# A change to a kernel

A Trainium2 kernel in Tile for eight cores. Each change is traced through the code before it is run; then its result is given, and at the end why.

## The inputs

From the reference program:

~~~python
kernel_name = 'mk_seq_preln_d1_jaxref_r4_5b733f'
~~~

The reference program's inputs, by name, type and shape, before any split over the cores:

~~~text
L0_attn_x: bfloat16 [1, 4096, 256]
L0_attn_w_qkv: bfloat16 [256, 768]
L0_attn_w_out: bfloat16 [256, 256]
L0_ffn_Wg: bfloat16 [8, 256, 256]
L0_ffn_Wu: bfloat16 [8, 256, 256]
L0_ffn_Wd: bfloat16 [8, 256, 256]
L0_ffn_Wr: bfloat16 [256, 8]
L0_ffn_temperature: bfloat16 [1]
~~~

## The kernel

This version passes the check below.

~~~python
import math
import numpy as np
import ml_dtypes
from concourse import bass, mybir
from concourse.libnrt import PhysicalAddress, get_fabric, logical_to_physical_core_id
A = mybir.AluOpType
F = mybir.ActivationFunctionType
X = mybir.AxisListType.X
BF = mybir.dt.bfloat16
F32 = mybir.dt.float32
POOL = mybir.EngineType.Pool
SP = mybir.EngineType.SP
NCORE = 8
TOK = 512
NT = 4
D = 256
H = 16
HD = 16
NE = 8
LOWER = 0.5 - math.log(4.0 / 3.0)
UPPER = 0.5
CENTER = 1.0 / math.e
M = HD + 1
def input_shard_spec():
    return {"L0_attn_x": (None, ("core_a", "core_b", "hbm"), None)}
def _tables():
    half = HD // 2
    inv = (1.0 / 10000.0 ** (np.arange(half, dtype=np.float32) / half)).astype(np.float32)
    fr = np.arange(NCORE * TOK, dtype=np.float32)[:, None] * inv[None, :]
    scale = float(HD ** (-0.25))
    cos = np.cos(fr) * scale
    sin = np.sin(fr) * scale
    cs = np.concatenate([cos, cos, -sin, sin], axis=1)
    cs = cs.reshape(NCORE, NT, 128, 32).transpose(0, 2, 1, 3).reshape(NCORE, 128, NT * 32)
    sel = np.zeros((NCORE, 128, NCORE), np.float32)
    for r in range(NCORE):
        sel[r, :, :r] = 1.0
    percore = np.concatenate([cs, sel], axis=2).astype(ml_dtypes.bfloat16)
    p = np.arange(128)
    ident = np.eye(128)
    caus = (p[:, None] <= p[None, :]) * 1.0
    block = (p[:, None] // HD == np.arange(8 * M)[None, :] // M) * 1.0
    neg = np.where(p[:, None] > p[None, :], -1e30, 0.0)
    cst = np.concatenate([ident, caus, neg, block], axis=1).astype(ml_dtypes.bfloat16)
    par = np.stack([(p // 16) % 2 == 0, (p // 16) % 2 == 1], axis=1)
    tri = np.broadcast_to((np.arange(8)[None, :] < np.arange(8)[:, None]).reshape(1, 64), (128, 64))
    f32c = np.concatenate([par, tri], axis=1).astype(np.float32)
    return percore, cst, f32c
def _zip(*gens):
    gens = [[g, n] for g, n in gens]
    while gens:
        for item in list(gens):
            for _ in range(item[1]):
                try:
                    next(item[0])
                except StopIteration:
                    gens.remove(item)
                    break
def _run(g):
    for _ in g:
        pass
def kernel(tc, ins, outs):
    nc = tc.nc
    V, S, P, T = nc.vector, nc.scalar, nc.gpsimd, nc.tensor
    x_d, out_d = ins["L0_attn_x"], outs[0]
    percore, cst_np, f32_np = _tables()
    t_pc = nc.inline_tensor(percore, name="t_percore")
    t_cst = nc.inline_tensor(cst_np, name="t_cst")
    t_f32 = nc.inline_tensor(f32_np, name="t_f32")
    wsc = nc.dram_tensor("wsc", [2, NE, 256], BF)
    G8 = [list(range(8))]
    with (
        tc.sbuf_pool(name="sb", bufs=1) as sb,
        tc.sbuf_pool(name="wk", bufs=3) as wk,
        tc.psum_pool(name="mm", bufs=4) as mm,
        tc.psum_pool(name="ac", bufs=4) as ac,
    ):
        S.preload_act_table_set("natural_log_exp_and_others")
        xs = sb.tile([128, NT, D], BF, name="xs")
        x_v = x_d[0].rearrange("(c p) d -> p c d", p=128)
        for h in range(2):
            nc.sync.dma_start(out=xs[:, 2 * h : 2 * h + 2], in_=x_v[:, 2 * h : 2 * h + 2])
        cst = sb.tile([128, 3 * 128 + 8 * M], BF, name="cst")
        nc.scalar.dma_start(out=cst[:], in_=t_cst[:, :])
        wqkv = sb.tile([128, 2, 768], BF, name="wqkv")
        nc.scalar.dma_start(out=wqkv[:], in_=ins["L0_attn_w_qkv"].rearrange("(k p) f -> p k f", p=128))
        pid = nc.scalar.partition_id()
        pc = sb.tile([128, NT * 32 + 8], BF, name="pc")
        nc.scalar.dma_start(out=pc[:], in_=t_pc[bass.ds(pid, 1)].rearrange("o p f -> p (o f)"))
        f32c = sb.tile([128, 66], F32, name="f32c")
        nc.sync.dma_start(out=f32c[:], in_=t_f32[:, :])
        wout = sb.tile([128, 2, D], BF, name="wout")
        nc.sync.dma_start(out=wout[:], in_=ins["L0_attn_w_out"].rearrange("(k p) f -> p k f", p=128))
        wr = sb.tile([128, 2, NE], BF, name="wr")
        nc.sync.dma_start(out=wr[:], in_=ins["L0_ffn_Wr"].rearrange("(k p) f -> p k f", p=128))
        tmp_d = ins["L0_ffn_temperature"]
        temp = sb.tile([128, 1], BF, name="temp")
        nc.sync.dma_start(out=temp[:], in_=tmp_d[:].unsqueeze(0).broadcast_to([128, 1]))
        wg = sb.tile([128, NE, 2, 256], BF, name="wg")
        wu = sb.tile([128, NE, 2, 256], BF, name="wu")
        wd = sb.tile([128, NE, 2, 256], BF, name="wd")
        for t, n, s in ((wg, "L0_ffn_Wg", 0), (wu, "L0_ffn_Wu", 0), (wg, "L0_ffn_Wg", 4), (wu, "L0_ffn_Wu", 4)):
            for e in range(s, s + 4, 2):
                nc.sync.dma_start(out=t[:, e : e + 2], in_=ins[n][e : e + 2].rearrange("e (k p) f -> p e k f", p=128))
        for e in range(0, NE, 2):
            nc.sync.dma_start(
                out=wd[:, e : e + 2], in_=ins["L0_ffn_Wd"][e : e + 2].rearrange("e (k p) f -> p e k f", p=128)
            )
        ident = cst[:, 0:128]
        caus = cst[:, 128:256]
        neg = cst[:, 256:384]
        block = cst[:, 384 : 384 + 8 * M]
        par = f32c[:, 0:2]
        tri = f32c[:, 2:66]
        sel = pc[:, NT * 32 : NT * 32 + 8]
        pcv = pc[:, 0 : NT * 32].rearrange("p (c f) -> p c f", f=32)
        wz = sb.tile([128, 512], BF, name="wz")
        V.memset(wz[:], 0.0)
        warm = mm.tile([128, 512], F32, name="warm", tag="mm")
        for _ in range(10):
            T.matmul(warm[:], wz[:, 0:128], wz[:], start=True, stop=True)
        vext = sb.tile([128, NT, H, M], BF, name="vext")
        V.memset(vext[:], 1.0)
        mhalf = sb.tile([128, 2], F32, name="mhalf")
        V.memset(mhalf[:], -0.5)
        eps = sb.tile([128, 1], F32, name="eps")
        V.memset(eps[:], 1e-5)
        xnT = sb.tile([128, 2, TOK], BF, name="xnT")
        kf = sb.tile([128, NT, 256], BF, name="kf")
        qf = sb.tile([128, NT, 256], BF, name="qf")
        qT = sb.tile([128, 2, TOK], BF, name="qT")
        kTm = sb.tile([128, 2, 2, TOK], BF, name="kTm")
        kvl = sb.tile([128, NT, 2, 8 * M], BF, name="kvl")
        tot = sb.tile([128, 2, 8 * M], F32, name="tot")
        cmp_ = sb.tile([128, 2 * M], F32, name="cmp")
        every = sb.tile([128, 8, 2 * M], F32, name="every")
        kvg = sb.tile([128, 2, 8 * M], BF, name="kvg")
        attnT = sb.tile([128, 2, TOK], BF, name="attnT")
        x2 = sb.tile([128, NT, D], F32, name="x2")
        xn2T = sb.tile([128, 2, TOK], BF, name="xn2T")
        lg = sb.tile([128, NT, NE], F32, name="lg")
        hs = sb.tile([128, NE, 2, TOK], BF, name="hs")
        xo = sb.tile([128, NT, D], BF, name="xo")
        wT = sb.tile([NE, 2, 256], BF, name="wT")
        wbc = sb.tile([128, 2, NE, 256], BF, name="wbc")
        gath = sb.tile([128, NT, NCORE, D], BF, name="gath")
        rt_ = sb.tile([128, 1], F32, name="rtmp")
        def hsl(h):
            return slice(h * 256, (h + 1) * 256)
        def csl(c):
            return slice(c * 128, (c + 1) * 128)
        mv1 = sb.tile([128, NT, 2], F32, name="mv1")
        rs1 = sb.tile([128, NT], F32, name="rs1")
        def ln1_stats(c):
            st = wk.tile([128, 6], F32, name="st", bufs=4)
            V.bn_stats(out=st[:], in_=xs[:, c])
            return st
        def ln1_aggr(c, st):
            V.bn_aggr(out=mv1[:, c], in_=st[:])
        def ln1_rstd(h):
            hc = slice(2 * h, 2 * h + 2)
            S.activation(out=rs1[:, hc], in_=mv1[:, hc, 1], func=F.Ln, bias=eps[:])
            S.activation(out=rs1[:, hc], in_=rs1[:, hc], func=F.Exp, scale=-0.5)
        def ln1_norm(c):
            xn = wk.tile([128, D], BF, name="xn", bufs=4)
            V.tensor_scalar(
                out=xn[:], in0=xs[:, c], scalar1=mv1[:, c, 0:1], scalar2=rs1[:, c : c + 1],
                op0=A.subtract, op1=A.mult,
            )
            return xn
        def xt(h, xns):
            tp = mm.tile([128, 2, 2, 128], BF, name="tp", tag="mm")
            for i in range(2):
                for k in range(2):
                    T.transpose(tp[:, k, i], xns[i][:, k * 128 : (k + 1) * 128], ident)
            return tp
        def xt_evac(h, tp, copy):
            copy(out=xnT[:, :, hsl(h)], in_=tp[:].rearrange("p k c t -> p k (c t)"))
        def proj(h, col, name):
            ps = mm.tile([128, 2, 256], F32, name=name, tag="mm")
            for i in range(2):
                for k in range(2):
                    T.matmul(
                        ps[:, i], xnT[:, k, csl(2 * h + i)], wqkv[:, k, col : col + 256],
                        start=(i == 0 and k == 0), stop=k == 1, skip_group_check=True,
                    )
            return ps
        def raw_evac(ps, nm):
            raw = wk.tile([128, 2, 256], BF, name="raw" + nm)
            S.copy(raw[:], ps[:])
            return raw
        def rope_m1(raw, h, nm, eng):
            m1 = wk.tile([128, 2, 256], BF, name="m1" + nm)
            eng.tensor_tensor(
                out=m1[:].rearrange("p c (h j) -> p c h j", j=16),
                in0=raw[:].rearrange("p c (h j) -> p c h j", j=16),
                in1=pcv[:, 2 * h : 2 * h + 2, 0:16].unsqueeze(2).broadcast_to([128, 2, 16, 16]),
                op=A.mult,
            )
            return m1
        def rope_m2(raw, h, nm):
            m2 = wk.tile([128, 2, 256], BF, name="m2" + nm)
            for i in range(2):
                V.tensor_tensor(
                    out=m2[:, i].rearrange("p (h s j) -> p h s j", s=2, j=8),
                    in0=raw[:, i].rearrange("p (h s j) -> p h s j", s=2, j=8)[:, :, ::-1, :],
                    in1=pcv[:, 2 * h + i, 16:32]
                    .rearrange("p (s j) -> p s j", s=2)
                    .unsqueeze(1)
                    .broadcast_to([128, 16, 2, 8]),
                    op=A.mult,
                )
            return m2
        def rope_add(m1, m2, nm):
            xr = wk.tile([128, 2, 256], BF, name="xr" + nm)
            V.tensor_tensor(out=xr[:], in0=m1[:], in1=m2[:], op=A.add)
            return xr
        def rope_exp(xr, nm):
            ex = wk.tile([128, 2, 256], BF, name="ex" + nm)
            S.activation(out=ex[:], in_=xr[:], func=F.Exp)
            return ex
        def elu_p1(xr):
            V.tensor_scalar(out=xr[:], in0=xr[:], scalar1=1.0, scalar2=None, op0=A.add)
        def elu(xr, ex, dst):
            V.tensor_scalar(out=ex[:], in0=ex[:], scalar1=1.0, scalar2=None, op0=A.min)
            V.tensor_tensor(out=dst, in0=xr[:], in1=ex[:], op=A.max)
        def vevac(ps, h):
            S.copy(vext[:, 2 * h : 2 * h + 2, :, 0:16], ps[:].rearrange("p c (h m) -> p c h m", m=16))
        blk2 = block.unsqueeze(1).broadcast_to([128, 2, 8 * M])
        def state(c, kvs, last):
            for hf in range(2):
                T.matmul(
                    kvs[:, hf], kf[:, c, hf * 128 : (hf + 1) * 128],
                    vext[:, c, hf * 8 : hf * 8 + 8].rearrange("p h m -> p (h m)"),
                    start=(c == 0 and hf == 0), stop=c == last, skip_group_check=True,
                )
        def prefix(c, kvs):
            V.tensor_tensor(out=kvl[:, c], in0=kvs[:], in1=blk2, op=A.mult)
        def total(kvs):
            V.tensor_tensor(out=tot[:], in0=kvs[:], in1=blk2, op=A.mult)
            V.tensor_reduce(
                out=cmp_[:].rearrange("p (a m) -> p a m", m=M),
                in_=tot[:].rearrange("p a (h m) -> p a m h", m=M),
                axis=X,
                op=A.add,
            )
        def recv():
            esel = sb.tile([128, 8, 2 * M], F32, name="esel")
            pre = sb.tile([128, 2 * M], F32, name="pre")
            V.tensor_tensor(
                out=esel[:], in0=every[:], in1=sel.unsqueeze(2).broadcast_to([128, 8, 2 * M]), op=A.mult
            )
            V.tensor_reduce(out=pre[:], in_=esel[:].rearrange("p r f -> p f r"), axis=X, op=A.add)
            return V.tensor_tensor(
                out=kvg[:].rearrange("p a (h m) -> p a h m", m=M),
                in0=pre[:].rearrange("p (a m) -> p a m", m=M).unsqueeze(2).broadcast_to([128, 2, 8, M]),
                in1=block.rearrange("p (h m) -> p h m", m=M).unsqueeze(1).broadcast_to([128, 2, 8, M]),
                op=A.mult,
            )
        def tr4(src, h, nm, pool=mm, tag="mm"):
            tp = pool.tile([128, 2, 2, 128], BF, name=nm, tag=tag)
            for k in range(2):
                for i in range(2):
                    T.transpose(tp[:, k, i], src[:, 2 * h + i, k * 128 : (k + 1) * 128], ident)
            return tp[:].rearrange("p k c t -> p k (c t)")
        def kt_evac(h, tp, e):
            S.activation(out=kTm[:, e, :, hsl(h)], in_=tp, func=F.Copy, scale=par[:, e : e + 1])
        def qt_evac(h, tp):
            S.copy(qT[:, :, hsl(h)], tp)
        def smat(c):
            at = wk.tile([128, 4, 4, 128], BF, name="at", bufs=2)
            sps = [mm.tile([128, 4, 128], F32, name="sp", tag="mm") for _ in range(4)]
            n4 = neg.unsqueeze(1).broadcast_to([128, 4, 128])
            for j in range(2):
                T.matmul(sps[j][:], ident, n4, start=True, stop=False, skip_group_check=True)
            for hf in range(2):
                for e in range(2):
                    for j in range(4):
                        pr = slice(32 * j, 32 * j + 32)
                        T.matmul(
                            sps[j][:, hf * 2 + e], kTm[pr, e, hf, csl(c)], qT[pr, hf, csl(c)],
                            start=(j >= 2 and hf == 0 and e == 0), stop=(hf == 1 and e == 1), skip_group_check=True,
                        )
            return at, sps
        def smask(at, sps):
            for j in (2, 3):
                V.tensor_tensor(
                    out=at[:, j], in0=sps[j][:], in1=caus.unsqueeze(1).broadcast_to([128, 4, 128]), op=A.mult
                )
            for j in (0, 1):
                S.activation(out=at[:, j], in_=sps[j][:], func=F.Relu)
        def avmat(c, at):
            av = ac.tile([128, H, M], F32, name="av", tag="ac")
            first = True
            for j in (2, 0, 3, 1):
                for hf in range(2):
                    for e in range(2):
                        h = hf * 8 + j * 2 + e
                        T.matmul(
                            av[:, h], at[:, j, hf * 2 + e], vext[:, c, h],
                            start=first, stop=False, skip_group_check=True,
                        )
                        first = False
            if c:
                inter(c, av, kvl[:, c])
            return av
        def inter(c, av, kv, last=False):
            for hf in range(2):
                T.matmul(
                    av[:, hf * 8 : hf * 8 + 8].rearrange("p h m -> p (h m)"), qT[:, hf, csl(c)], kv[:, hf],
                    start=False, stop=last, skip_group_check=True,
                )
        def norm(c, av):
            dn = wk.tile([128, H], F32, name="dn")
            V.tensor_scalar(out=dn[:], in0=av[:, :, 16], scalar1=1e-6, scalar2=None, op0=A.max)
            V.reciprocal(out=dn[:], in_=dn[:])
            a = wk.tile([128, H, HD], BF, name="attn")
            V.tensor_tensor(
                out=a[:], in0=av[:, :, 0:16], in1=dn[:].unsqueeze(2).broadcast_to([128, H, HD]), op=A.mult
            )
            return a[:].rearrange("p h m -> p (h m)")
        def att_t(c, a):
            tp = mm.tile([128, 2, 128], BF, name="tpa", tag="mm")
            for k in range(2):
                T.transpose(tp[:, k], a[:, k * 128 : (k + 1) * 128], ident)
            S.copy(attnT[:, :, csl(c)], tp[:])
        def oproj(c):
            po = mm.tile([128, D], F32, name="po", tag="mm")
            for hf in range(2):
                T.matmul(po[:], attnT[:, hf, csl(c)], wout[:, hf], start=hf == 0, stop=hf == 1)
            return po
        mv2 = sb.tile([128, NT, 2], F32, name="mv2")
        rs2 = sb.tile([128, NT], F32, name="rs2")
        def resid(c, po):
            V.tensor_tensor(out=x2[:, c], in0=po[:], in1=xs[:, c], op=A.add)
            st = wk.tile([128, 6], F32, name="st2")
            V.bn_stats(out=st[:], in_=x2[:, c])
            V.bn_aggr(out=mv2[:, c], in_=st[:])
            V.tensor_scalar(out=rs2[:, c : c + 1], in0=mv2[:, c, 1:2], scalar1=1e-5, scalar2=None, op0=A.add)
            P.tensor_tensor(out=rs2[:, c : c + 1], in0=rs2[:, c : c + 1], in1=mhalf[:, 0:1], op=A.pow)
        def ln2(c, tp):
            xn2 = wk.tile([128, D], BF, name="xn2")
            V.tensor_scalar(
                out=xn2[:], in0=x2[:, c], scalar1=mv2[:, c, 0:1], scalar2=rs2[:, c : c + 1],
                op0=A.subtract, op1=A.mult,
            )
            for k in range(2):
                T.transpose(tp[:, k, c % 2], xn2[:, k * 128 : (k + 1) * 128], ident)
        def ln2_evac(h, tp):
            S.copy(xn2T[:, :, hsl(h)], tp[:].rearrange("p k c t -> p k (c t)"))
        def logits(h):
            pl = ac.tile([128, 2, NE], F32, name="pl", tag="ac")
            for i in range(2):
                for k in range(2):
                    T.matmul(
                        pl[:, i], xn2T[:, k, csl(2 * h + i)], wr[:, k],
                        start=(i == 0 and k == 0), stop=k == 1, skip_group_check=True,
                    )
            V.tensor_scalar(
                out=lg[:, 2 * h : 2 * h + 2], in0=pl[:], scalar1=rt_[:], scalar2=0.5, op0=A.mult, op1=A.mult
            )
        def gu(h, e):
            g = mm.tile([128, 2, 256], F32, name="g", tag="mm")
            u = mm.tile([128, 2, 256], F32, name="u", tag="mm")
            for t, w in ((g, wg), (u, wu)):
                for i in range(2):
                    for k in range(2):
                        T.matmul(
                            t[:, i], w[:, e, k, i * 128 : (i + 1) * 128], xn2T[:, k, hsl(h)],
                            start=(i == 0 and k == 0), stop=k == 1, skip_group_check=True,
                        )
            sg = wk.tile([128, 2, 256], BF, name="sg")
            S.activation(out=sg[:], in_=g[:], func=F.Silu)
            V.tensor_tensor(out=hs[:, e, :, hsl(h)], in0=u[:], in1=sg[:], op=A.mult)
        def gus(h, es):
            for e in es:
                gu(h, e)
                yield
        def wmul(h, es):
            for e in es:
                V.tensor_tensor(
                    out=hs[:, e, :, hsl(h)], in0=hs[:, e, :, hsl(h)],
                    in1=wbc[:, h, e].unsqueeze(1).broadcast_to([128, 2, 256]), op=A.mult,
                )
                yield
        def rt(name, dt=F32):
            return sb.tile([128, NT, NE], dt, name=name)
        def router():
            inh, d0, d1, w0, zz, fb, th = (rt(n) for n in ("inh", "d0", "d1", "w0", "zz", "fb", "th"))
            t, t2, rk, wb = rt("eta"), rt("etb"), rt("rk"), rt("wb", BF)
            u = sb.tile([128, 2, NT, NE], F32, name="eu")
            pw = sb.tile([128, NT, NE, NE], F32, name="pw")
            pe = sb.tile([128, NT, NE, NE], F32, name="pe")
            s1 = sb.tile([128, NT], F32, name="s1")
            s2 = sb.tile([128, NT], F32, name="s2")
            S.activation(out=th[:], in_=lg[:], func=F.Tanh)
            P.tensor_scalar(out=inh[:], in0=th[:], scalar1=0.5, scalar2=0.5, op0=A.mult, op1=A.add)
            P.tensor_scalar(out=d0[:], in0=inh[:], scalar1=CENTER, scalar2=None, op0=A.subtract)
            yield
            S.activation(out=d1[:], in_=d0[:], func=F.Abs)
            S.activation(out=t[:], in_=d1[:], func=F.Tanh, scale=-5.0)
            S.activation(out=t2[:], in_=d1[:], func=F.Tanh, scale=-0.5 / 0.3)
            P.tensor_scalar(out=u[:, 0], in0=t[:], scalar1=-1.0, scalar2=1.0, op0=A.mult, op1=A.add)
            P.tensor_scalar(out=u[:, 1], in0=t2[:], scalar1=-1.0, scalar2=1.0, op0=A.mult, op1=A.add)
            V.tensor_scalar(out=zz[:], in0=inh[:], scalar1=LOWER, scalar2=None, op0=A.is_ge)
            V.scalar_tensor_tensor(out=zz[:], in0=inh[:], scalar=UPPER, in1=zz[:], op0=A.is_le, op1=A.mult)
            yield
            dj = d1[:].unsqueeze(2).broadcast_to([128, NT, NE, NE])
            de = d1[:].unsqueeze(3).broadcast_to([128, NT, NE, NE])
            trib = tri.rearrange("p (e j) -> p e j", j=8).unsqueeze(1).broadcast_to([128, NT, NE, NE])
            V.tensor_tensor(out=pe[:], in0=dj, in1=de, op=A.is_equal)
            P.tensor_tensor(out=pe[:], in0=pe[:], in1=trib, op=A.mult)
            yield
            V.tensor_tensor(out=pw[:], in0=dj, in1=de, op=A.is_lt)
            P.tensor_tensor(out=pw[:], in0=pw[:], in1=pe[:], op=A.add)
            yield
            V.reciprocal(out=u[:], in_=u[:])
            yield
            V.scalar_tensor_tensor(out=w0[:], in0=t[:], scalar=1.0, in1=u[:, 0], op0=A.add, op1=A.mult)
            V.scalar_tensor_tensor(out=fb[:], in0=t2[:], scalar=1.0, in1=u[:, 1], op0=A.add, op1=A.mult)
            V.tensor_tensor(out=w0[:], in0=w0[:], in1=zz[:], op=A.mult)
            V.tensor_reduce(out=s1[:], in_=w0[:], axis=X, op=A.add)
            yield
            V.tensor_reduce(out=rk[:], in_=pw[:], axis=X, op=A.add)
            V.scalar_tensor_tensor(out=fb[:], in0=rk[:], scalar=1.5, in1=fb[:], op0=A.is_lt, op1=A.mult)
            yield
            V.tensor_scalar(out=s1[:], in0=s1[:], scalar1=1e-8, scalar2=None, op0=A.is_lt)
            P.tensor_tensor(out=fb[:], in0=fb[:], in1=s1[:].unsqueeze(2).broadcast_to([128, NT, NE]), op=A.mult)
            P.tensor_tensor(out=w0[:], in0=w0[:], in1=fb[:], op=A.add)
            yield
            V.tensor_reduce(out=s2[:], in_=w0[:], axis=X, op=A.add)
            V.tensor_scalar(out=s2[:], in0=s2[:], scalar1=1e-8, scalar2=None, op0=A.max)
            V.reciprocal(out=s2[:], in_=s2[:])
            V.tensor_tensor(out=wb[:], in0=w0[:], in1=s2[:].unsqueeze(2).broadcast_to([128, NT, NE]), op=A.mult)
            yield
            tpw = ac.tile([NE, NT, 128], BF, name="tpw", tag="ac")
            for c in range(NT):
                T.transpose(tpw[:, c], wb[:, c], ident)
            S.copy(wT[:], tpw[:].rearrange("e (h c) t -> e h (c t)", h=2))
            for h in range(2):
                nc.sync.dma_start(out=wsc[h], in_=wT[:, h])
            for h in range(2):
                nc.sync.dma_start(out=wbc[:, h], in_=wsc[h].unsqueeze(0).broadcast_to([128, NE, 256]))
            yield
        def down(c, yo):
            y = yo[c // 2][:, c % 2]
            for e in range(NE):
                for i in range(2):
                    T.matmul(
                        y, hs[:, e, i, csl(c)], wd[:, e, i],
                        start=(e == 0 and i == 0 and c % 2 == 0), stop=(e == NE - 1 and i == 1), skip_group_check=True,
                    )
            V.tensor_tensor(out=xo[:, c], in0=y, in1=x2[:, c], op=A.add)
        def send_out(cc, c):
            ov = out_d[0].rearrange("(r c p) d -> p c r d", p=128, c=NT)
            for arm in tc.SwitchCoreId([POOL, SP], n=128):
                r = arm.logical % 8
                if r == 0:
                    nc.sync.dma_start(out=ov[:, c, 0], in_=xo[:, c])
                    cc.wait_inc(cc.sems[1 + c], 7 * 8, acquire=[gath[:, c, 1:8]])
                    nc.sync.dma_start(out=ov[:, c, 1:8], in_=gath[:, c, 1:8])
                else:
                    dst = PhysicalAddress.from_phys(
                        logical_to_physical_core_id(arm.logical - r, arm.node_id_4), node_id=arm.node_id_4
                    )
                    mask = get_fabric().get_dma_mask(arm.pa.rid, int(arm.pa.se_id), dst.rid, int(dst.se_id))
                    engs = [i for i in range(16) if mask >> i & 1][-8:]
                    cc.remote_dma(
                        gath[:, c, r], xo[:, c], remote_sem=cc.sems[1 + c], pid=dst.pnc,
                        routing_id=dst.rid, dma_engine_mask=sum(1 << i for i in engs),
                    )
        def S_copy(out, in_):
            S.copy(out, in_)
        def body(cc):
            st = [ln1_stats(0), ln1_stats(1)]
            ln1_aggr(0, st[0])
            ln1_aggr(1, st[1])
            ln1_rstd(0)
            st += [ln1_stats(2), ln1_stats(3)]
            xn = [ln1_norm(0), ln1_norm(1)]
            ln1_aggr(2, st[2])
            ln1_aggr(3, st[3])
            ln1_rstd(1)
            tpa = xt(0, xn[0:2])
            xt_evac(0, tpa, S_copy)
            V.reciprocal(out=rt_[:], in_=temp[:])
            xn += [ln1_norm(2), ln1_norm(3)]
            tpb = xt(1, xn[2:4])
            xt_evac(1, tpb, V.tensor_copy)
            kp0 = proj(0, 256, "kp")
            rk0 = raw_evac(kp0, "k")
            kp1 = proj(1, 256, "kp")
            vp0 = proj(0, 512, "vp")
            m10, m20 = rope_m1(rk0, 0, "k", V), rope_m2(rk0, 0, "k")
            rk1 = raw_evac(kp1, "k")
            xk0 = rope_add(m10, m20, "k")
            ek0 = rope_exp(xk0, "k")
            qp0 = proj(0, 0, "qp")
            vevac(vp0, 0)
            vp1 = proj(1, 512, "vp")
            elu_p1(xk0)
            m11, m21 = rope_m1(rk1, 1, "k", V), rope_m2(rk1, 1, "k")
            elu(xk0, ek0, kf[:, 0:2])
            xk1 = rope_add(m11, m21, "k")
            ek1 = rope_exp(xk1, "k")
            rq0 = raw_evac(qp0, "q")
            vevac(vp1, 1)
            kvt = ac.tile([128, 2, 8 * M], F32, name="kvt", tag="ac")
            kvs = ac.tile([128, 2, 8 * M], F32, name="kvs", tag="ac")
            qp1 = proj(1, 0, "qp")
            state(0, kvt, 3)
            state(1, kvt, 3)
            state(0, kvs, 2)
            tk0 = tr4(kf, 0, "tpk")
            elu_p1(xk1)
            mq0 = rope_m1(rq0, 0, "q", P)
            rq1 = raw_evac(qp1, "q")
            mq1 = rope_m1(rq1, 1, "q", P)
            nq0 = rope_m2(rq0, 0, "q")
            elu(xk1, ek1, kf[:, 2:4])
            state(2, kvt, 3)
            state(3, kvt, 3)
            kt_evac(0, tk0, 0)
            kt_evac(0, tk0, 1)
            xq0 = rope_add(mq0, nq0, "q")
            eq0 = rope_exp(xq0, "q")
            total(kvt)
            inc = cc.remote_dma_broadcast_einops(every[:], cmp_[:], remote_sem=cc.sems[0], repeat="R p f -> S p R f")
            cc.wait_inc(cc.sems[0], inc, acquire=[every[:]])
            tk1 = tr4(kf, 1, "tpk")
            elu_p1(xq0)
            nq1 = rope_m2(rq1, 1, "q")
            elu(xq0, eq0, qf[:, 0:2])
            tq0 = tr4(qf, 0, "tpq")
            qt_evac(0, tq0)
            xq1 = rope_add(mq1, nq1, "q")
            eq1 = rope_exp(xq1, "q")
            lut = sb.tile([128, 1], BF, name="lut")
            S.activation(out=lut[:], in_=eq1[:, 0, 0:1], func=F.Silu)
            kt_evac(1, tk1, 0)
            kt_evac(1, tk1, 1)
            prefix(1, kvs)
            state(1, kvs, 2)
            elu_p1(xq1)
            prefix(2, kvs)
            state(2, kvs, 2)
            elu(xq1, eq1, qf[:, 2:4])
            s0 = smat(0)
            tq1 = tr4(qf, 1, "tpq", ac, "ac")
            smask(*s0)
            qt_evac(1, tq1)
            prefix(3, kvs)
            s1 = smat(1)
            avs = [avmat(0, s0[0])]
            smask(*s1)
            s2 = smat(2)
            avs.append(avmat(1, s1[0]))
            recv()
            inter(0, avs[0], kvg, True)
            inter(1, avs[1], kvg, True)
            smask(*s2)
            s3 = smat(3)
            a0 = norm(0, avs[0])
            avs.append(avmat(2, s2[0]))
            inter(2, avs[2], kvg, True)
            smask(*s3)
            a1 = norm(1, avs[1])
            att_t(0, a0)
            att_t(1, a1)
            avs.append(avmat(3, s3[0]))
            inter(3, avs[3], kvg, True)
            po0 = oproj(0)
            po1 = oproj(1)
            a2 = norm(2, avs[2])
            resid(0, po0)
            a3 = norm(3, avs[3])
            resid(1, po1)
            att_t(2, a2)
            att_t(3, a3)
            tpA = ac.tile([128, 2, 2, 128], BF, name="tp2", tag="ac")
            ln2(0, tpA)
            po2 = oproj(2)
            po3 = oproj(3)
            resid(2, po2)
            ln2(1, tpA)
            ln2_evac(0, tpA)
            logits(0)
            resid(3, po3)
            gu(0, 0)
            tpB = ac.tile([128, 2, 2, 128], BF, name="tp2", tag="ac")
            ln2(2, tpB)
            ln2(3, tpB)
            ln2_evac(1, tpB)
            logits(1)
            router_steps = router()
            for e in range(1, NE):
                gu(0, e)
                next(router_steps)
            for e in range(0, 5):
                gu(1, e)
                next(router_steps, None)
            _run(router_steps)
            _zip((gus(1, range(5, NE)), 1), (wmul(0, range(NE)), 2))
            yo = [ac.tile([128, 2, D], F32, name=f"yo{i}", tag="ac") for i in range(2)]
            down(0, yo)
            down(1, yo)
            _run(wmul(1, range(NE)))
            down(2, yo)
            down(3, yo)
        with tc.collective(replica_groups=G8, shared_outs=[every[:], gath[:]], sems=1 + NT) as cc:
            with tc.manual_schedule(engines={mybir.EngineType.PE, mybir.EngineType.Activation, mybir.EngineType.DVE}):
                body(cc)
            for c in range(NT):
                send_out(cc, c)
~~~

## The check

Each version is built for the chip and then run in the instruction-level simulator with its race detector on. The run must end, and the outputs must be finite and agree with the reference within bounds. A version can fail by a data race, a semaphore race, a deadlock, NaN or inf, wrong values, a read of memory that it has not written, or a refusal by the build. The simulator fills memory that was never written with NaN and refuses most reads of bytes that still belong to an earlier tile. Tile gives a tile its slot at its first write; tiles of one tag take their slots in the order in which the code first writes them, while other ready work may be reordered; a deadlock over slots is found when the kernel is built. The race detector takes semaphore waits and drains, with what follows from them, as order. Queue order serves between TensorE's matmuls and transposes, except in the row-tile case below; on another engine it does not order a compute instruction's write after an earlier compute instruction's read, whatever the distance. It also counts as data races, when nothing orders them, two engines on one PSUM bank and 32-partition quadrant, reads included; two matmuls from different row tiles of one tiling mode into one bank and quadrant; and two Pool instructions in which different Q7 cores both read or both write the same 16 partitions, the cores being counted from each operand's start partition. A wait on an engine's compute instruction covers its earlier compute instructions. Most reads of SBUF or PSUM bytes last written under another tensor's name are refused, padding included.

## Change 1, to the kernel above

~~~diff
--- before.py
+++ after.py
@@ -75,7 +75,6 @@
         tc.psum_pool(name="mm", bufs=4) as mm,
         tc.psum_pool(name="ac", bufs=4) as ac,
     ):
-        S.preload_act_table_set("natural_log_exp_and_others")
         xs = sb.tile([128, NT, D], BF, name="xs")
         x_v = x_d[0].rearrange("(c p) d -> p c d", p=128)
         for h in range(2):
@@ -84,6 +83,7 @@
         nc.scalar.dma_start(out=cst[:], in_=t_cst[:, :])
         wqkv = sb.tile([128, 2, 768], BF, name="wqkv")
         nc.scalar.dma_start(out=wqkv[:], in_=ins["L0_attn_w_qkv"].rearrange("(k p) f -> p k f", p=128))
+        S.preload_act_table_set("natural_log_exp_and_others")
         pid = nc.scalar.partition_id()
         pc = sb.tile([128, NT * 32 + 8], BF, name="pc")
         nc.scalar.dma_start(out=pc[:], in_=t_pc[bass.ds(pid, 1)].rearrange("o p f -> p (o f)"))
@@ -116,9 +116,9 @@
         pcv = pc[:, 0 : NT * 32].rearrange("p (c f) -> p c f", f=32)
         wz = sb.tile([128, 512], BF, name="wz")
         V.memset(wz[:], 0.0)
-        warm = mm.tile([128, 512], F32, name="warm", tag="mm")
-        for _ in range(10):
-            T.matmul(warm[:], wz[:, 0:128], wz[:], start=True, stop=True)
+        def warmup(bank, n):
+            for _ in range(n):
+                T.matmul(bank, wz[:, 0:128], wz[:], start=True, stop=True, skip_group_check=True)
         vext = sb.tile([128, NT, H, M], BF, name="vext")
         V.memset(vext[:], 1.0)
         mhalf = sb.tile([128, 2], F32, name="mhalf")
@@ -176,8 +176,8 @@
             return tp
         def xt_evac(h, tp, copy):
             copy(out=xnT[:, :, hsl(h)], in_=tp[:].rearrange("p k c t -> p k (c t)"))
-        def proj(h, col, name):
-            ps = mm.tile([128, 2, 256], F32, name=name, tag="mm")
+        def proj(h, col, name, pool=mm, tag="mm"):
+            ps = pool.tile([128, 2, 256], F32, name=name, tag=tag)
             for i in range(2):
                 for k in range(2):
                     T.matmul(
@@ -198,10 +198,10 @@
                 op=A.mult,
             )
             return m1
-        def rope_m2(raw, h, nm):
+        def rope_m2(raw, h, nm, eng):
             m2 = wk.tile([128, 2, 256], BF, name="m2" + nm)
             for i in range(2):
-                V.tensor_tensor(
+                eng.tensor_tensor(
                     out=m2[:, i].rearrange("p (h s j) -> p h s j", s=2, j=8),
                     in0=raw[:, i].rearrange("p (h s j) -> p h s j", s=2, j=8)[:, :, ::-1, :],
                     in1=pcv[:, 2 * h + i, 16:32]
@@ -220,10 +220,12 @@
             S.activation(out=ex[:], in_=xr[:], func=F.Exp)
             return ex
         def elu_p1(xr):
-            V.tensor_scalar(out=xr[:], in0=xr[:], scalar1=1.0, scalar2=None, op0=A.add)
-        def elu(xr, ex, dst):
+            p1 = wk.tile([128, 2, 256], BF, name="p1", bufs=4)
+            V.tensor_scalar(out=p1[:], in0=xr[:], scalar1=1.0, scalar2=None, op0=A.add)
+            return p1
+        def elu(p1, ex, dst):
             V.tensor_scalar(out=ex[:], in0=ex[:], scalar1=1.0, scalar2=None, op0=A.min)
-            V.tensor_tensor(out=dst, in0=xr[:], in1=ex[:], op=A.max)
+            V.tensor_tensor(out=dst, in0=p1[:], in1=ex[:], op=A.max)
         def vevac(ps, h):
             S.copy(vext[:, 2 * h : 2 * h + 2, :, 0:16], ps[:].rearrange("p c (h m) -> p c h m", m=16))
         blk2 = block.unsqueeze(1).broadcast_to([128, 2, 8 * M])
@@ -257,8 +259,9 @@
                 in1=block.rearrange("p (h m) -> p h m", m=M).unsqueeze(1).broadcast_to([128, 2, 8, M]),
                 op=A.mult,
             )
-        def tr4(src, h, nm, pool=mm, tag="mm"):
-            tp = pool.tile([128, 2, 2, 128], BF, name=nm, tag=tag)
+        def tr4(src, h, nm, tp=None):
+            if tp is None:
+                tp = mm.tile([128, 2, 2, 128], BF, name=nm, tag="mm")
             for k in range(2):
                 for i in range(2):
                     T.transpose(tp[:, k, i], src[:, 2 * h + i, k * 128 : (k + 1) * 128], ident)
@@ -289,8 +292,9 @@
                 )
             for j in (0, 1):
                 S.activation(out=at[:, j], in_=sps[j][:], func=F.Relu)
-        def avmat(c, at):
-            av = ac.tile([128, H, M], F32, name="av", tag="ac")
+        def avmat(c, at, av=None):
+            if av is None:
+                av = ac.tile([128, H, M], F32, name="av", tag="ac")
             first = True
             for j in (2, 0, 3, 1):
                 for hf in range(2):
@@ -310,15 +314,22 @@
                     av[:, hf * 8 : hf * 8 + 8].rearrange("p h m -> p (h m)"), qT[:, hf, csl(c)], kv[:, hf],
                     start=False, stop=last, skip_group_check=True,
                 )
-        def norm(c, av):
-            dn = wk.tile([128, H], F32, name="dn")
-            V.tensor_scalar(out=dn[:], in0=av[:, :, 16], scalar1=1e-6, scalar2=None, op0=A.max)
-            V.reciprocal(out=dn[:], in_=dn[:])
-            a = wk.tile([128, H, HD], BF, name="attn")
-            V.tensor_tensor(
-                out=a[:], in0=av[:, :, 0:16], in1=dn[:].unsqueeze(2).broadcast_to([128, H, HD]), op=A.mult
-            )
-            return a[:].rearrange("p h m -> p (h m)")
+        def norm2(cs, avs):
+            dns = []
+            for c in cs:
+                dn = wk.tile([128, H], F32, name="dn")
+                V.tensor_scalar(out=dn[:], in0=avs[c][:, :, 16], scalar1=1e-6, scalar2=None, op0=A.max)
+                dns.append(dn)
+            for dn in dns:
+                V.reciprocal(out=dn[:], in_=dn[:])
+            res = []
+            for c, dn in zip(cs, dns):
+                a = wk.tile([128, H, HD], BF, name="attn")
+                V.tensor_tensor(
+                    out=a[:], in0=avs[c][:, :, 0:16], in1=dn[:].unsqueeze(2).broadcast_to([128, H, HD]), op=A.mult
+                )
+                res.append(a[:].rearrange("p h m -> p (h m)"))
+            return res
         def att_t(c, a):
             tp = mm.tile([128, 2, 128], BF, name="tpa", tag="mm")
             for k in range(2):
@@ -331,13 +342,19 @@
             return po
         mv2 = sb.tile([128, NT, 2], F32, name="mv2")
         rs2 = sb.tile([128, NT], F32, name="rs2")
-        def resid(c, po):
-            V.tensor_tensor(out=x2[:, c], in0=po[:], in1=xs[:, c], op=A.add)
-            st = wk.tile([128, 6], F32, name="st2")
-            V.bn_stats(out=st[:], in_=x2[:, c])
-            V.bn_aggr(out=mv2[:, c], in_=st[:])
-            V.tensor_scalar(out=rs2[:, c : c + 1], in0=mv2[:, c, 1:2], scalar1=1e-5, scalar2=None, op0=A.add)
-            P.tensor_tensor(out=rs2[:, c : c + 1], in0=rs2[:, c : c + 1], in1=mhalf[:, 0:1], op=A.pow)
+        def resid2(cs, pos):
+            sts = []
+            for c, po in zip(cs, pos):
+                V.tensor_tensor(out=x2[:, c], in0=po[:], in1=xs[:, c], op=A.add)
+            for c in cs:
+                st = wk.tile([128, 6], F32, name="st2")
+                V.bn_stats(out=st[:], in_=x2[:, c])
+                sts.append(st)
+            for c, st in zip(cs, sts):
+                V.bn_aggr(out=mv2[:, c], in_=st[:])
+            sl = slice(cs[0], cs[-1] + 1)
+            V.tensor_scalar(out=rs2[:, sl], in0=mv2[:, sl, 1], scalar1=1e-5, scalar2=None, op0=A.add)
+            P.tensor_tensor(out=rs2[:, sl], in0=rs2[:, sl], in1=mhalf[:], op=A.pow)
         def ln2(c, tp):
             xn2 = wk.tile([128, D], BF, name="xn2")
             V.tensor_scalar(
@@ -472,6 +489,8 @@
         def S_copy(out, in_):
             S.copy(out, in_)
         def body(cc):
+            w0 = mm.tile([128, 512], F32, name="warm", tag="mm")
+            warmup(w0[:], 10)
             st = [ln1_stats(0), ln1_stats(1)]
             ln1_aggr(0, st[0])
             ln1_aggr(1, st[1])
@@ -490,115 +509,117 @@
             kp0 = proj(0, 256, "kp")
             rk0 = raw_evac(kp0, "k")
             kp1 = proj(1, 256, "kp")
-            vp0 = proj(0, 512, "vp")
-            m10, m20 = rope_m1(rk0, 0, "k", V), rope_m2(rk0, 0, "k")
+            vp0 = proj(0, 512, "vp", ac, "ac")
+            vp1 = proj(1, 512, "vp", ac, "ac")
+            qp0 = proj(0, 0, "qp")
+            qp1 = proj(1, 0, "qp")
             rk1 = raw_evac(kp1, "k")
+            m10, m20 = rope_m1(rk0, 0, "k", V), rope_m2(rk0, 0, "k", V)
             xk0 = rope_add(m10, m20, "k")
+            pk0 = elu_p1(xk0)
+            vevac(vp0, 0)
             ek0 = rope_exp(xk0, "k")
-            qp0 = proj(0, 0, "qp")
-            vevac(vp0, 0)
-            vp1 = proj(1, 512, "vp")
-            elu_p1(xk0)
-            m11, m21 = rope_m1(rk1, 1, "k", V), rope_m2(rk1, 1, "k")
-            elu(xk0, ek0, kf[:, 0:2])
+            rq0 = raw_evac(qp0, "q")
+            m11, m21 = rope_m1(rk1, 1, "k", V), rope_m2(rk1, 1, "k", V)
+            elu(pk0, ek0, kf[:, 0:2])
             xk1 = rope_add(m11, m21, "k")
+            pk1 = elu_p1(xk1)
             ek1 = rope_exp(xk1, "k")
-            rq0 = raw_evac(qp0, "q")
+            rq1 = raw_evac(qp1, "q")
             vevac(vp1, 1)
+            mq0 = rope_m1(rq0, 0, "q", P)
+            mq1 = rope_m1(rq1, 1, "q", P)
             kvt = ac.tile([128, 2, 8 * M], F32, name="kvt", tag="ac")
             kvs = ac.tile([128, 2, 8 * M], F32, name="kvs", tag="ac")
-            qp1 = proj(1, 0, "qp")
+            tq1 = ac.tile([128, 2, 2, 128], BF, name="tpq1", tag="ac")
+            av0 = ac.tile([128, 512], F32, name="av", tag="ac")
+            warmup(av0[:], 2)
+            state(0, kvs, 2)
             state(0, kvt, 3)
             state(1, kvt, 3)
-            state(0, kvs, 2)
             tk0 = tr4(kf, 0, "tpk")
-            elu_p1(xk1)
-            mq0 = rope_m1(rq0, 0, "q", P)
-            rq1 = raw_evac(qp1, "q")
-            mq1 = rope_m1(rq1, 1, "q", P)
-            nq0 = rope_m2(rq0, 0, "q")
-            elu(xk1, ek1, kf[:, 2:4])
+            warmup(av0[:], 4)
+            nq0 = rope_m2(rq0, 0, "q", V)
+            elu(pk1, ek1, kf[:, 2:4])
+            kt_evac(0, tk0, 0)
+            kt_evac(0, tk0, 1)
             state(2, kvt, 3)
             state(3, kvt, 3)
-            kt_evac(0, tk0, 0)
-            kt_evac(0, tk0, 1)
+            tk1 = tr4(kf, 1, "tpk")
             xq0 = rope_add(mq0, nq0, "q")
+            pq0 = elu_p1(xq0)
             eq0 = rope_exp(xq0, "q")
             total(kvt)
             inc = cc.remote_dma_broadcast_einops(every[:], cmp_[:], remote_sem=cc.sems[0], repeat="R p f -> S p R f")
             cc.wait_inc(cc.sems[0], inc, acquire=[every[:]])
-            tk1 = tr4(kf, 1, "tpk")
-            elu_p1(xq0)
-            nq1 = rope_m2(rq1, 1, "q")
-            elu(xq0, eq0, qf[:, 0:2])
+            nq1 = rope_m2(rq1, 1, "q", V)
+            xq1 = rope_add(mq1, nq1, "q")
+            eq1 = rope_exp(xq1, "q")
+            elu(pq0, eq0, qf[:, 0:2])
+            pq1 = elu_p1(xq1)
+            warmup(av0[:], 4)
             tq0 = tr4(qf, 0, "tpq")
             qt_evac(0, tq0)
-            xq1 = rope_add(mq1, nq1, "q")
-            eq1 = rope_exp(xq1, "q")
-            lut = sb.tile([128, 1], BF, name="lut")
-            S.activation(out=lut[:], in_=eq1[:, 0, 0:1], func=F.Silu)
-            kt_evac(1, tk1, 0)
-            kt_evac(1, tk1, 1)
             prefix(1, kvs)
             state(1, kvs, 2)
-            elu_p1(xq1)
+            elu(pq1, eq1, qf[:, 2:4])
+            s0 = smat(0)
             prefix(2, kvs)
             state(2, kvs, 2)
-            elu(xq1, eq1, qf[:, 2:4])
-            s0 = smat(0)
-            tq1 = tr4(qf, 1, "tpq", ac, "ac")
+            tq1v = tr4(qf, 1, "tpq", tq1)
+            kt_evac(1, tk1, 0)
             smask(*s0)
-            qt_evac(1, tq1)
+            kt_evac(1, tk1, 1)
+            qt_evac(1, tq1v)
+            s1 = smat(1)
+            avs = [avmat(0, s0[0], av0[:, 0 : H * M].rearrange("p (h m) -> p h m", m=M))]
+            smask(*s1)
             prefix(3, kvs)
-            s1 = smat(1)
-            avs = [avmat(0, s0[0])]
-            smask(*s1)
             s2 = smat(2)
             avs.append(avmat(1, s1[0]))
             recv()
+            smask(*s2)
             inter(0, avs[0], kvg, True)
             inter(1, avs[1], kvg, True)
-            smask(*s2)
             s3 = smat(3)
-            a0 = norm(0, avs[0])
             avs.append(avmat(2, s2[0]))
             inter(2, avs[2], kvg, True)
+            a0, a1 = norm2((0, 1), avs)
             smask(*s3)
-            a1 = norm(1, avs[1])
+            lut = sb.tile([128, 1], BF, name="lut")
+            S.activation(out=lut[:], in_=s3[0][:, 0, 0, 0:1], func=F.Silu)
             att_t(0, a0)
             att_t(1, a1)
             avs.append(avmat(3, s3[0]))
             inter(3, avs[3], kvg, True)
             po0 = oproj(0)
             po1 = oproj(1)
-            a2 = norm(2, avs[2])
-            resid(0, po0)
-            a3 = norm(3, avs[3])
-            resid(1, po1)
+            a2, a3 = norm2((2, 3), avs)
+            resid2((0, 1), (po0, po1))
             att_t(2, a2)
             att_t(3, a3)
+            po2 = oproj(2)
+            po3 = oproj(3)
             tpA = ac.tile([128, 2, 2, 128], BF, name="tp2", tag="ac")
             ln2(0, tpA)
-            po2 = oproj(2)
-            po3 = oproj(3)
-            resid(2, po2)
             ln2(1, tpA)
             ln2_evac(0, tpA)
+            resid2((2, 3), (po2, po3))
             logits(0)
-            resid(3, po3)
             gu(0, 0)
             tpB = ac.tile([128, 2, 2, 128], BF, name="tp2", tag="ac")
             ln2(2, tpB)
             ln2(3, tpB)
             ln2_evac(1, tpB)
+            gu(0, 1)
             logits(1)
             router_steps = router()
-            for e in range(1, NE):
+            for e in range(2, NE):
+                next(router_steps)
                 gu(0, e)
-                next(router_steps)
             for e in range(0, 5):
+                next(router_steps, None)
                 gu(1, e)
-                next(router_steps, None)
             _run(router_steps)
             _zip((gus(1, range(5, NE)), 1), (wmul(0, range(NE)), 2))
             yo = [ac.tile([128, 2, D], F32, name=f"yo{i}", tag="ac") for i in range(2)]
~~~

### Trace

1. The diff, hunk by hunk.
 - `preload_act_table_set` moves behind two DMA issues on the Activation queue.
 - The `warm` tile becomes `warmup(bank, n)`.
 - `proj` takes a pool and a tag.
 - `rope_m2` takes an engine.
 - `elu_p1` writes a new `p1` tile (wk, bufs=4).
 - `tr4` and `avmat` accept a tile that already exists.
 - `norm2` and `resid2` work on pairs of chunks.
 - `body` is reordered. `vp0` and `vp1` go to `ac`, and `tq1` and `av0` are named early in `ac`. The `kt_evac(1, ...)` calls go behind `smat(0)`, one on each side of `smask(*s0)`. `lut` reads `s3[0]`. The router steps shift.

2. Table preload and warm-up. The preload still stands before every ACTIVATE. `w0` takes an mm slot at its first matmul. It is written with start and stop each time, reads `wz` after its memset, and is never read. `wz` is written under its own name. This closes.

3. `elu_p1`. `p1` is out of place, so `rope_exp` and `elu_p1` both only read `xr`. Four `p1` tiles (pk0, pk1, pq0, pq1) fit bufs=4. `elu(pk0, ek0, ...)` reads bytes that `V.tensor_scalar` wrote. Closed.

4. `norm2` and `resid2`. The calls pass c = 0,1 and then 2,3, and `avs` holds at least those indices by then: avs[0..1] by the first call, avs[0..3] by the second. In `resid2`, `sl` is 2 wide, `mv2[:, sl, 1]` is [128, 2] and `mhalf` is [128, 2], all fp32 in SBUF, which GpSimd may read. `dn` has two live tiles in three slots, and so has `attn`. When the tiles for chunks 2 and 3 are first written, `att_t(0)` and `att_t(1)` already stand earlier in the text, so the third and fourth `attn` tiles can recycle. Closed.

5. `av0`. The tile is [128, 512] fp32, one bank, and the view takes 16 × 17 = 272 columns. The warm-up matmuls write it, and `avmat(0)` begins with `start=True`. By the Trainium skill's PSUM page that clears the written-bits over the whole bank and overwrites, so later heads overwrite on clear bits. The zeros from `wz` are harmless.

6. The `ac` slots (4), in order of first write: vp0, vp1, av0 (from `warmup(av0[:], 2)`), kvs. Then kvt needs one back; `vevac(vp0, 0)` stands earlier, so it has one. tq1 is first written at `tr4(qf, 1, "tpq", tq1)` and takes vp1's slot, freed by `vevac(vp1, 1)`. av1 takes kvt's slot after `total(kvt)`. av2 takes tq1's after `qt_evac(1, tq1v)`, and av3 takes kvs's after `prefix(3, kvs)`. tpA takes av0's after `norm2((0, 1), avs)`. Every release precedes its taker in the text. Closed for `ac`.

7. The `mm` slots (4), in order of first write: w0, tpa, tpb, kp0 fill the four.
 - kp1 takes w0's slot, since w0 has no later access.
 - qp0 takes tpa's after `xt_evac(0)`.
 - qp1 takes tpb's after `xt_evac(1)`.
 - tk0 takes kp0's after `rk0`.
 - tk1 takes kp1's after `rk1`.
 - tq0 takes qp0's after `rq0`.
 Before `smat(0)` the holders are qp1, tk0, tk1 and tq0.

8. Can `smat(0)` get four slots? It makes `sps = [mm.tile(...) for _ in range(4)]`. qp1 is done with (`rq1 = raw_evac(qp1, "q")`), tk0 too (`kt_evac(0, tk0, 0)` and `kt_evac(0, tk0, 1)`), and tq0 too (`qt_evac(0, tq0)`). tk1 is not: its readers `kt_evac(1, tk1, 0)` and `kt_evac(1, tk1, 1)` both stand after `s0 = smat(0)`. So three slots are free, and the fourth `sp` must have tk1's slot. In the kernel before the change both calls stood ahead of `smat(0)`.

9. Could those readers run while PE waits? The body is under `manual_schedule` for PE, Activation and DVE, so the printed order is taken as each queue's order. On PE, `smat(0)` issues the two `neg` matmuls into sps[0] and sps[1]. Then at hf=0, e=0 it writes sps[0], sps[1], sps[2] (third free slot) and sps[3] (fourth). PE stops at sps[3] until tk1 is released. At that point sps[0] has its mask and the (0,0) block only; its (0,1), (1,0) and (1,1) blocks lie behind the stopped matmul.

10. On Activation the order is `qt_evac(0, tq0)`, `kt_evac(1, tk1, 0)`, then `smask(*s0)`'s two Relu calls on sps[0] and sps[1], then `kt_evac(1, tk1, 1)`. The first `kt_evac` can run, since tk1's transposes precede. The Relu on sps[0] reads all of `sps[j][:]`, so it needs the matmul at hf=1, e=1, which is behind sps[3] on PE. ScalarE's queue is strict FIFO by the Trainium skill's TensorE page, so `kt_evac(1, tk1, 1)` sits behind that Relu. The tile's release depends on both its readers.

11. The cycle is therefore PE at sps[3] → release of tk1 → `kt_evac(1, tk1, 1)` → Relu of sps[0] → PE's later matmuls into sps[0] → sps[3]. Would another choice of slot break it? No: all mm tiles share tag "mm" with bufs=4, and one is held by tk1 whichever slot that is. DVE cannot help either, since its mask work on sps[2] and sps[3] waits on the same PE stop.

12. The remaining places, briefly. `lut` reads `s3[0][:, 0, 0, 0:1]`, written by `smask(*s3)` just before. After `smat(0)`, `smat(1)` needs sps[0..3] released by `smask(*s0)`, which stands before it. `next(router_steps)` runs six times before the loop of five with a default, and `_run` ends the rest; the generator's steps stay in order. The last `gu` tiles use mm as before.

13. Weighing. Only the tk1 slot stands out. It does not depend on timing: three free slots for four tiles, with the last holder's final reader queued behind work that needs the fourth tile. A slot deadlock is found when the kernel is built, ahead of any race or value check. The forecast is a deadlock. The only doubt is whether Activation could be reordered, which `manual_schedule` speaks against.

Verdict before the run: it deadlocks (chance of passing: 4 in 100).

### Result

The version deadlocked.

~~~text
concourse.bass_interp.DeadlockException: Deadlock detected!
Tile sp_371 (needed by I-377, InstMatmult from kernel.py::283) is waiting for a slot of tag 'mm' of pool 'mm' (bufs=4); all of that tag's slots are held by sp_368, sp_369, sp_370, tpk_326.
If the tiles on a line above must be live at the same time, raise bufs= for their tag or give some of them another tag.
Core 0, ins I-378, InstMatmult from kernel.py::283 deadlocked waiting for instruction I-377, InstMatmult from kernel.py::283 to start in instruction I-378
Core 0, ins I-379, InstMatmult from kernel.py::283 deadlocked waiting for instruction I-378, InstMatmult from kernel.py::283 to start in instruction I-379
Core 0, ins I-384, InstMatmult from kernel.py::283 deadlocked waiting for instruction I-383, InstMatmult from kernels/tile_own_d
~~~

## Trying a fix

Steps 8 to 11 found it: sp_371, needed by I-377, is the fourth sp tile of smat(0), and tpk_326 is tk1, whose last reader kt_evac(1, tk1, 1) follows smask(*s0). Both reads must leave Activation before that Relu; the message's last line is cut.

~~~diff
--- before.py
+++ after.py
@@ -564,11 +564,11 @@
             state(1, kvs, 2)
             elu(pq1, eq1, qf[:, 2:4])
+            kt_evac(1, tk1, 0)
+            kt_evac(1, tk1, 1)
             s0 = smat(0)
             prefix(2, kvs)
             state(2, kvs, 2)
             tq1v = tr4(qf, 1, "tpq", tq1)
-            kt_evac(1, tk1, 0)
             smask(*s0)
-            kt_evac(1, tk1, 1)
             qt_evac(1, tq1v)
             s1 = smat(1)
~~~

Both readers of tk1 need only its transposes and par, so its slot is free before the fourth sp tile. smat issues nothing on Activation, hence only kt_evac(1, tk1, 1) changes place in that queue. Later mm tiles find earlier releases, and the ac order closes as well. The remaining risk is a race or a later slot fault that the build stop hid, in norm2, resid2 or the early av0; none shows in the code. Chance of passing: 88 in 100.

The patched version passed the check.

The run confirms that freeing tk1 ahead of smask(*s0) removes the deadlock, and that the rest of the change passes; the patched version was not run on a chip. The patch cures the fault for the check. It gives up the placing of the second evacuation behind the Relus.

## Why change 1 failed

The rule that decides the case is that a slot stays taken until its tile's last access has finished, together with `manual_schedule`, under which an instruction that has to wait holds up everything written after it on its engine; that tag mm has four slots, one of them held by tk1, comes from `bufs=4` and the message. Before the change both evacuations of tk1 stood ahead of `smat(0)`, so neither could queue behind a Relu whose matmuls stand on PE behind the first one into the fourth score tile.

On a chip. The build stops while the instructions are being ordered, so no program exists and nothing reaches a chip.

The trace in hindsight. The forecast was right, and by the true cause. Steps 8 to 11 decided it, and they hold.

One side remark is false. Step 12 says "`_run` ends the rest". `router()` has 10 yields, and the loops make 6 + 5 = 11 `next` calls, so the generator is already exhausted and `_run` finds nothing. This does not touch the finding.

Step 13's doubt whether Activation could be reordered is settled by the result: no reordering freed tk1. The closings of steps 2 to 7 and 12 for the remaining hunks are borne out, as far as the check goes, by the pass of the patched version, which leaves those lines as the change wrote them.

To carry over. When a change moves a reader of a tile past the start of a group that needs that tile's slot, check that no reader of the tile is queued behind an instruction that waits on work which the group issues after it asks for the slot.
